# A change to a kernel

A Trainium2 kernel in raw Bass. Each change is traced through the code before it is run; then its result is given, and at the end why.

## The inputs

The reference program's inputs, by name, type and shape:

~~~text
x: float32 [2, 1024, 512]
ctx_512: float32 [2, 2048, 256]
L0_xattn_Wk: float32 [512, 512]
L0_xattn_bk: float32 [512]
L0_xattn_Wq: float32 [512, 512]
L0_xattn_bq: float32 [512]
L0_xattn_Wv: float32 [512, 512]
L0_xattn_bv: float32 [512]
L0_xattn_Wck: float32 [256, 512]
L0_xattn_bck: float32 [512]
L0_xattn_Wcq: float32 [512, 512]
L0_xattn_bcq: float32 [512]
L0_xattn_Wcv: float32 [256, 512]
L0_xattn_bcv: float32 [512]
L0_xattn_Wp: float32 [512, 512]
L0_xattn_bp: float32 [512]
L0_ffn_Wr: float32 [8, 512]
L0_ffn_W1: float32 [8, 512, 2048]
L0_ffn_b1: float32 [8, 2048]
L0_ffn_W2: float32 [8, 2048, 512]
L0_ffn_b2: float32 [8, 512]
L1_xattn_Wq: float32 [512, 512]
L1_xattn_bq: float32 [512]
L1_xattn_Wk: float32 [256, 512]
L1_xattn_bk: float32 [512]
L1_xattn_Wv: float32 [256, 512]
L1_xattn_bv: float32 [512]
L1_xattn_Wo: float32 [512, 512]
L1_xattn_bo: float32 [512]
L1_ffn_rhs: float32 [512, 512]
~~~

## The kernel

This version passes the check below. Parts that the changes do not touch are left out, as marked.

~~~python
from contextlib import ExitStack
import numpy as np
import concourse.bass as bass
from concourse import mybir
F32 = mybir.dt.float32
F16 = mybir.dt.float16
BF16 = mybir.dt.bfloat16
ALU = mybir.AluOpType
ACT = mybir.ActivationFunctionType
AX = mybir.AxisListType
P = 128
B, T, TC = 2, 1024, 2048
C, CC, F, E = 512, 256, 2048, 8
H, D = 16, 32
CH = 512
NX, NCTX = B * T // CH, B * TC // CH
TT = CH // P
CT, CCT, FT = C // P, CC // P, F // P
HG = CT
HPG = P // D
QC = T // CH
WS = 64.0
SROW = 3 * D
SK = SROW + 1
SCALE = float(np.float32(1.0 / np.sqrt(D)))
EXP_SCALE = SCALE / (WS * WS)
SHIFT = 2.0 ** 15
# ... lines 28 to 36 stand in the diff
    return ap.rearrange("(k p) n -> p k n", p=P)
def wait_alone(eng, passed, sem, value):
    eng.wait_ge(sem, value)
    eng.sem_inc(passed, 1)
def chunk_of(ap, i):
    return ap.rearrange("g c p n -> c p g n")[bass.ds(i, 1)].rearrange("a p g n -> (a p) g n")
def values_of(ap, i):
    return ap.rearrange("g k p t c -> k p g t c")[bass.ds(i, 1)].rearrange("a p g t c -> (a p) g t c")
def by_group(ap):
    return ap.rearrange("p (g c) -> p g c", g=HG)
# ... lines 47 to 58 left out
    def sb(self, name, shape, dt):
        return self.stack.enter_context(self.nc.sbuf_tensor(f"{self.name}_{name}", shape, dt))
# ... lines 61 to 74 left out
class Ring:
    def __init__(self, groups, freer, depth=RING):
        self.groups, self.freer, self.depth, self.n = groups, freer, depth, len(groups)
# ... lines 78 to 81 left out
    def last_user(self, g):
        p = g - self.depth
# ... lines 84 to 86 left out
        p = max(j for j in range(self.n) if j % self.depth == g % self.depth)
        who = self.freer[self.groups[p][0]]
        return who, self.upto(who, p)
    def index(self, kind, *rest):
        return self.groups.index((kind, *rest))
    def before(self, kinds, g):
# ... lines 93 to 97 left out
        mm = pe.matmul(out, ll(k), rh(k), start=False, stop=k == n - 1)
# ... lines 99 to 101 left out
def layer_norm(dve, s, x, xn, ready, std_done):
# ... lines 103 to 108 left out
    dve.tensor_scalar(s.var[:], s.mv[:, :, 1], EPS, None, ALU.add).then_inc(s.var_ready, 1)
# ... lines 110 to 122 left out
def project_context(nc, io, scr, const):
    with Stage(nc, "ctx") as s:
# ... lines 125 to 137 left out
        v = s.sb("v", [P, 2, HG, TT, P], F32)
# ... lines 139 to 150 left out
        with nc.Block() as block:
            @block.sync
            def _(sp):
                for started in (stored,):
                    sp.sem_inc(started, START)
# ... lines 156 to 160 left out
                with sp.Fori(0, NCTX) as i:
                    wait_alone(sp, s.sp_passed, tr_done, START + i * CCT)
                    sp.dma_start(cin[:], ctx_c[bass.ds(i, 1)].rearrange("a p t c -> (a p) t c")).then_inc(in_loaded, 16)
                    for z in range(2):
                        wait_alone(sp, s.sp_passed, dve_free, i * NF + CCT + CT * (z + 1) + NF)
                        for part, dst in ((kh, scr["KH"]), (kl, scr["KL"])):
                            sp.dma_start(chunk_of(dst[z], i), part[:, z]).then_inc(stored, 16)
                    for z in range(2):
                        wait_alone(sp, s.sp_passed, dve_free, i * NF + CCT + 2 * CT + TT * (z + 1) + NF)
                        sp.dma_start(values_of(scr["VC"][z], i), v[:, z]).then_inc(stored, 16)
                sp.wait_ge(stored, START + NST * NCTX)
            @block.tensor
            def _(pe):
                for started in (tr_done, grp_done, norm_done,):
                    pe.sem_inc(started, START)
                with pe.Fori(0, NCTX) as i:
                    pe.wait_ge(in_loaded, 16 * i + 16)
                    for g, (kind, z, j) in enumerate(r.groups):
# ... lines 179 to 182 left out
                        if kind == "t":
                            for t in range(TT):
                                mm = pe.transpose(out[:, t * P:(t + 1) * P], cin[:, t, c], const["ident"][:])
# ... lines 186 to 195 left out
                    for z in range(2):
                        pe.wait_ge(sq_done, START + i * 2 * CT + CT * (z + 1))
                        for j in range(CT):
                            mm = pe.matmul(norm[0:H, z, :], const["headsum"][:, j, :], sq[:, z, j, :], start=j == 0, stop=j == CT - 1)
# ... lines 200 to 220 left out
            def _(pool):
                for started in (sq_done,):
                    pool.sem_inc(started, START)
# ... lines 224 to 230 left out
            def _(dve):
                dve.sem_inc(dve_free, NF)
# ... lines 233 to 238 left out
                with dve.Fori(0, NCTX) as i:
                    for g, (kind, z, j) in enumerate(r.groups):
                        bank = ring[:, g % RING, :]
                        if kind == "v":
# ... lines 243 to 245 left out
                            dve.scalar_tensor_tensor(out=v[:, z, :, j, :], in0=by_group(bank), scalar=1.0 / WS, in1=by_group(brow[:, z, :]),
                                                     op0=ALU.mult, op1=ALU.add).then_inc(dve_free, 1)
# ... lines 248 to 251 left out
                        else:
                            dve.scalar_tensor_tensor(out=kl[:, z, j, :], in0=bank, scalar=bcol_s[:, z, j:j + 1],
                                                     in1=kh[:, z, j, :], op0=ALU.add, op1=ALU.subtract).then_inc(dve_free, 1)
                    for z in range(2):
                        dve.wait_ge(norm_done, START + 2 * i + z + 1)
                        dve.tensor_reduce(const["kmax_ctx"][:, z, bass.ds(i, 1)], norm[0:H, z, :], AX.X, ALU.max).then_inc(norm_read, 1)
def shift_rows(nc, s, const, sets, first, votes, rows=None):
    N = len(sets)
    kb = s.sb("kb", [H, N, B], F32)
    rows = rows or s.sb("rows", [H, N, B * T], F16)
# ... lines 262 to 265 left out
    with nc.Block() as block:
        @block.vector
        def _(dve):
            for n, (q2, kmax, chunks, _) in enumerate(sets):
                dve.tensor_reduce(kb[:, n, :], kmax.rearrange("h (b c) -> h b c", c=chunks), AX.X, ALU.max).then_inc(kb_done, 1)
# ... lines 271 to 283 left out
            dve.tensor_copy(const["exact"][:, first:first + N], votes[:, 0:N]).then_inc(flags_done, 1)
        @block.tensor
        def _(pe):
            pe.wait_ge(top_done, N + 1)
            pe.matmul(votes[:, 0:N], const["ones"][0:H, 0:1], over[:], start=True, stop=True).then_inc(votes_done, 1)
        @block.scalar
        def _(act):
            for n, (q2, _, _, _) in enumerate(sets):
                act.wait_ge(prod_done, B * (n + 1))
                act.activation(q2, q2, ACT.Sqrt).then_inc(root_done, 1)
        @block.sync
        def _(sp):
            for n, (_, _, _, dst) in enumerate(sets):
                sp.wait_ge(rows_done, n + 1)
                for g in range(HG):
                    sp.dma_start(dst[g].rearrange("b h t -> h b t"),
                                 rows[g * HPG:(g + 1) * HPG, n, :].rearrange("h (b t) -> h b t", b=B)).then_inc(rows_stored, 16)
            sp.wait_ge(rows_stored, 16 * HG * N)
def exact_shifts(nc, name, const, scr, keys, source, causal, which):
    with Stage(nc, name) as s:
        seg = Segment(s, "seg", keys, source, causal, False, 0, 1)
        QT, KC, TURNS = T // P, keys // CH, HG * B
        rows = s.sb("rows", [HPG * QT, P], F16)
        part = s.sb("part", [P, HPG * QT, KC], F32)
        edge = s.sb("edge", [P, 2, CH], F32)
        most = s.sb("most", [P, HPG * QT], F32)
        sc = s.pb("sc", [P, 4, CH])
# ... lines 311 to 320 left out
        with nc.Block() as block:
            @block.sync
            def _(sp):
                def body():
                    sp.sem_inc(rows_stored, START)
# ... lines 326 to 334 left out
            def _(pe):
                def body():
                    with pe.Fori(0, TURNS) as n:
                        pe.wait_ge(seg.loaded, (n + 1) * seg.loads)
                        for u, (h, qt, kc) in enumerate(tiles_):
                            pe.wait_ge(read, n * NT + u + 1)
                            pe.matmul(sc[:, u % 4, :], seg.q[0:SROW, h, qt * P:(qt + 1) * P], seg.k[0:SROW, h, kc * CH:(kc + 1) * CH],
                                      start=True, stop=True).then_inc(mm_done, 1)
                        pe.wait_ge(most_done, n + 1)
                        pe.transpose(turned[:], most[:], const["ident"][:]).then_inc(turned_done, 1)
                when_flagged(pe, body)
            @block.gpsimd
            def _(pool):
                def body():
                    with pool.Fori(0, TURNS) as n:
                        e = 0
                        for u, (h, qt, kc) in enumerate(tiles_):
                            if on_edge[u]:
                                e += 1
                                wait_alone(pool, s.pool_passed, edge_out, n * NE + e)
                                cut = edge[:, (e - 1) % 2, :]
                                pool.affine_select(out=cut, in_=cut, compare_op=ALU.is_ge, fill=-3e38, base=qt * P - kc * CH,
# ... lines 357 to 360 left out
            def _(dve):
                def body():
                    dve.sem_inc(read, 4)
                    with dve.Fori(0, TURNS) as n:
                        dve.memset(part[:], -3e38).then_inc(cleared, 1)
                        dve.wait_ge(cleared, n + 1)
                        e = 0
                        for u, (h, qt, kc) in enumerate(tiles_):
                            out = part[:, h * QT + qt, kc:kc + 1]
                            dve.wait_ge(mm_done, n * NT + u + 1)
                            if not on_edge[u]:
                                dve.tensor_reduce(out, sc[:, u % 4, :], AX.X, ALU.max).then_inc(read, 1)
                                continue
                            e += 1
                            dve.tensor_copy(edge[:, (e - 1) % 2, :], sc[:, u % 4, :]).then_inc(edge_out, 1)
                            dve.wait_ge(edge_cut, n * NE + e)
                            dve.tensor_reduce(out, edge[:, (e - 1) % 2, :], AX.X, ALU.max).then_inc(read, 1)
                        dve.wait_ge(read, (n + 1) * NT + 4)
                        dve.tensor_reduce(most[:], part[:], AX.X, ALU.max).then_inc(most_done, 1)
# ... lines 380 to 382 left out
def project_tokens(nc, io, scr, const):
    with Stage(nc, "tok") as s:
# ... lines 385 to 399 left out
        v = s.sb("v", [P, HG, TT, P], F32)
        sq = s.sb("sq", [P, 3, CT, CH], BF16)
        q2 = s.sb("q2", [H, 2, B * T], F32)
# ... lines 403 to 415 left out
        with nc.Block() as block:
            @block.sync
            def _(sp):
                for started in (stored,):
                    sp.sem_inc(started, START)
# ... lines 421 to 427 left out
                with sp.Fori(0, NX) as i:
                    wait_alone(sp, s.sp_passed, s.xn_ready, START + i * TT)
                    sp.dma_start(x[:], x_c[bass.ds(i, 1)].rearrange("a p t c -> (a p) t c")).then_inc(x_loaded, 16)
                    for z in range(3):
                        wait_alone(sp, s.sp_passed, dve_free, i * NF + CT + CT * (z + 1) + NF)
                        for part, (n, zz) in ((kh, (dests[z][0], dests[z][2])), (kl, (dests[z][1], dests[z][2]))):
                            sp.dma_start(chunk_of(scr[n] if zz is None else scr[n][zz], i), part[:, z]).then_inc(stored, 16)
                    wait_alone(sp, s.sp_passed, dve_free, i * NF + r.n + NF)
                    sp.dma_start(values_of(scr["VS"], i), v[:]).then_inc(stored, 16)
                sp.wait_ge(stored, START + NST * NX)
            @block.tensor
            def _(pe):
                for started in (tr_done, grp_done, norm_done,):
                    pe.sem_inc(started, START)
                with pe.Fori(0, NX) as i:
                    pe.wait_ge(s.xn_ready, START + i * TT + TT)
                    for g, (kind, z, j) in enumerate(r.groups):
# ... lines 445 to 448 left out
                        if kind == "t":
                            for t in range(TT):
                                mm = pe.transpose(out[:, t * P:(t + 1) * P], xn[:, t, c], const["ident"][:])
# ... lines 452 to 461 left out
                    for z in range(3):
# ... lines 463 to 465 left out
                        for j in range(CT):
                            mm = pe.matmul(norm[0:H, z % 2, :], const["headsum"][:, j, :], sq[:, z, j, :], start=j == 0, stop=j == CT - 1)
# ... lines 468 to 490 left out
            def _(pool):
                for started in (sq_done,):
                    pool.sem_inc(started, START)
# ... lines 494 to 500 left out
            def _(dve):
                for started in (s.xn_ready,):
                    dve.sem_inc(started, START)
                dve.sem_inc(dve_free, NF)
# ... lines 505 to 510 left out
                with dve.Fori(0, NX) as i:
# ... lines 512 to 514 left out
                    for g, (kind, z, j) in enumerate(r.groups):
                        bank = ring[:, g % RING, :]
                        if kind == "v":
                            dve.wait_ge(grp_done, START + i * NP + g - CT + 1)
                            dve.scalar_tensor_tensor(out=v[:, :, j, :], in0=by_group(bank), scalar=1.0 / WS, in1=by_group(brow[:]),
                                                     op0=ALU.mult, op1=ALU.add).then_inc(dve_free, 1)
# ... lines 521 to 524 left out
                        else:
                            dve.scalar_tensor_tensor(out=kl[:, z, j, :], in0=bank, scalar=bcol_s[:, z, j:j + 1],
                                                     in1=kh[:, z, j, :], op0=ALU.add, op1=ALU.subtract).then_inc(dve_free, 1)
# ... lines 528 to 533 left out
        shift_rows(nc, s, const, [(q2[:, 0, :], kmax[:], QC, scr["M"][0]), (q2[:, 1, :], const["kmax_ctx"][:, 0, :], TC // CH, scr["M"][1])], 0, norm[0:1, 0, :])
class Segment:
    def __init__(self, s, name, keys, source, causal, final, sub, per_turn):
        self.name, self.kt, self.source, self.causal, self.final = name, keys // P, source, causal, final
        self.sub, self.per_turn = sub, per_turn
        self.k = s.sb(f"{name}_k", [SK, HPG, keys], F16)
        self.q = s.sb(f"{name}_q", [SK, HPG, T], F16)
        self.v = s.sb(f"{name}_v", [P, self.kt, P], F32)
        self.loaded, self.v_loaded = s.sems(f"{name}_loaded {name}_v_loaded")
        self.loads = 0
    def load(self, sp, scr, n):
        kh, kl, v, m, z = self.source
        KC = self.kt * P // CH
        dmas = []
        for h in range(HPG):
            for row, kpart, qpart in ((0, kh, "QH"), (1, kl, "QH"), (2, kh, "QL")):
                rows = slice(row * D, (row + 1) * D)
                for buf, part, chunks in ((self.k, kpart, KC), (self.q, scr[qpart][z], QC)):
                    src = part.rearrange("g c p n -> (g c) p n")[bass.ds(n * chunks, chunks)]
                    dmas.append((buf[rows, h, :].rearrange("p (c n) -> p c n", n=CH), src[:, h * D:(h + 1) * D, :].rearrange("c p n -> p c n")))
        dmas.append((self.q[SROW:SK], m.rearrange("g b h t -> (g b) h t")[bass.ds(n, 1)]))
        for dst, src in dmas:
            sp.dma_start(dst, src).then_inc(self.loaded, 16)
        self.loads = 16 * len(dmas)
        sp.dma_start(self.v[:].rearrange("p (k t) c -> p k (t c)", t=TT),
                     v.rearrange("g k p t c -> (g k) p (t c)")[bass.ds(n * KC, KC)].rearrange("k p n -> p k n")).then_inc(self.v_loaded, 16)
def attention(nc, name, const, scr, make_segments, turns):
    with Stage(nc, name) as s:
        segments = make_segments(s)
        chunks, steps = [], []
        for seg in segments:
            for qc in range(QC):
                kts = range(4 * qc + 4) if seg.causal else range(seg.kt)
                for m, kt in enumerate(kts):
                    cut = max(0, kt - 4 * qc) * P if seg.causal else 0
                    masked = seg.causal and kt >= 4 * qc
                    adder = "pe" if m in (PE_SUMS_CAUSAL if seg.causal else PE_SUMS) and len(kts) > 4 and cut == 0 else "dve"
                    steps.append((seg, len(chunks), kt, cut, masked, adder, m == 0, m == len(kts) - 1))
                chunks.append((seg, qc, len(steps) - len(kts), len(steps)))
        S, NC = len(steps), len(chunks)
        U, NO = 2 * S, sum(c[0].final for c in chunks)
        assert S % 4 == 0 and NC % 2 == 0
        SLOTS = 3
        with_self = segments[0].causal
        def added(step):
            if step < 0:
                return added(S + step) - added(S - 1)
            return sum(x[5] == "dve" for x in steps[:step + 1])
        ND, NM = added(S - 1), sum(x[4] for x in steps)
        masks = lambda step: sum(x[4] for x in steps[:step + 1])
        outs = lambda c: sum(x[0].final for x in chunks[:c + 1])
        direct = lambda c: [t for t in range(chunks[c][2], chunks[c][3]) if steps[t][5] == "pe"]
        pt = s.sb("pt", [P, 4, HPG, CH], F32)
        acc = s.sb("acc", [P, 2, HPG, CH], F32)
        o = s.sb("o", [P, 2, CH], F32)
        den = s.sb("den", [P, 2, CH], F32)
        rcp = s.sb("rcp", [P, CH], F32)
        t_out = s.sb("t_out", [P, NO, CH], F32)
        y_self = s.sb("y_self", [P, QC, CH], F32)
        yh = s.sb("yh", [P, NO, CH], F16)
        yl = s.sb("yl", [P, NO, CH], F16)
        sc = s.pb("sc", [P, 2 * SLOTS, CH])
        po = s.pb("po", [P, CH])
        pden = s.pb("pden", [P, CH])
        rows_set, qk_done, exp_done, pv_done, mask_done, add_done = s.sems("rows_set qk_done exp_done pv_done mask_done add_done")
        o_copied, den_done, den_read, rcp_done, fin_done = s.sems("o_copied den_done den_read rcp_done fin_done")
        y_full, yh_done, y_done, stored = s.sems("y_full yh_done y_done stored")
        def slot_need(u):
            p = u - SLOTS if u >= SLOTS else max(j for j in range(U) if j % SLOTS == u % SLOTS) - U
            return p + 1 + U
        def over_turns(eng, turn, events):
            due = {}
            for f, lag in events:
                for c in range(NC):
                    at = chunks[c][3] + lag
                    due.setdefault(at % S, []).append((f, c, at >= S))
            def do(n, i, first):
                for f, c, wrapped in due.get(i, []):
                    if not (wrapped and first):
                        f(n - 1 if wrapped else n, c)
            turn(0, True, False, lambda i: do(0, i, True))
            with eng.Fori(1, turns - 1) as n:
                turn(n, False, False, lambda i: do(n, i, False))
            turn(turns - 1, False, True, lambda i: do(turns - 1, i, False))
            for i in sorted(due):
                for f, c, wrapped in due[i]:
                    if wrapped:
                        f(turns - 1, c)
        with nc.Block() as block:
            @block.sync
            def _(sp):
                sp.sem_inc(stored, START)
                def load(seg, n, turn):
                    end = max(i for i, x in enumerate(steps) if x[0] is seg) + 1
                    wait_alone(sp, s.sp_passed, pv_done, turn * S + end)
                    seg.load(sp, scr, n)
                def store(seg, turn):
                    own = [c for c in range(NC) if chunks[c][0] is seg]
                    wait_alone(sp, s.sp_passed, y_done, START + turn * NO + outs(own[-1]))
                    for part, dst in ((yh, scr["YH"]), (yl, scr["YL"])):
                        a = outs(own[0]) - 1
                        dst = dst.rearrange("g c p n -> (g c) p n")[bass.ds((turn * seg.per_turn + seg.sub) * QC, QC)]
                        sp.dma_start(dst.rearrange("c p n -> p c n"), part[:, a:a + QC, :]).then_inc(stored, 16)
# ... lines 637 to 639 left out
                with sp.Fori(0, turns - 1) as i:
# ... lines 641 to 644 left out
                for seg in segments:
                    if seg.final:
                        store(seg, turns - 1)
                sp.wait_ge(stored, START + 32 * turns * sum(x.final for x in segments))
            @block.tensor
            def _(pe):
                def scores(n, u):
                    step, pair = steps[u // 2], u % 2
                    seg, chunk, kt, cut = step[:4]
                    if u // 2 == chunks[chunk][2] and chunks[chunk][1] == 0 and pair == 0:
                        pe.wait_ge(seg.loaded, (n + 1) * seg.loads)
                    pe.wait_ge(exp_done, n * U + slot_need(u))
                    q0 = chunks[chunk][1] * CH
                    for h in range(2):
                        head = 2 * pair + h
                        mm = pe.matmul(sc[:, 2 * (u % SLOTS) + h, cut:CH], seg.k[:, head, kt * P:(kt + 1) * P],
                                       seg.q[:, head, q0 + cut:q0 + CH], start=True, stop=True)
                    mm.then_inc(qk_done, 1)
                def values(n, i):
                    seg, chunk, kt, cut, masked, adder, first, last = steps[i]
                    if first and chunks[chunk][1] == 0:
                        pe.wait_ge(seg.v_loaded, 16 * n + 16)
                    pe.wait_ge(exp_done, n * U + 2 * i + 2 + U)
                    if masked:
                        pe.wait_ge(mask_done, n * NM + masks(i))
                    if adder == "pe":
                        if i == direct(chunk)[0]:
                            pe.wait_ge(den_read, START + n * NC + chunk)
                        for h in range(HPG):
                            pe.matmul(pden[h * D:(h + 1) * D, :], const["ones"][:, 0:D], pt[:, i % 4, h, :],
                                      start=i == direct(chunk)[0], stop=False, skip_group_check=True)
                    if first:
                        pe.wait_ge(o_copied, START + n * NC + chunk)
                    for h in range(HPG):
                        part = slice(h * D, (h + 1) * D)
                        mm = pe.matmul(po[part, cut:CH], seg.v[:, kt, part], pt[:, i % 4, h, cut:CH], start=first, stop=last,
                                       skip_group_check=True)
                    mm.then_inc(pv_done, 1)
                def denominators(n, c):
                    pe.wait_ge(add_done, n * ND + added(chunks[c][3] - 1) + ND)
                    if not direct(c):
                        pe.wait_ge(den_read, START + n * NC + c)
                    for h in range(HPG):
                        mm = pe.matmul(pden[h * D:(h + 1) * D, :], const["ones"][:, 0:D], acc[:, c % 2, h, :],
                                       start=not direct(c), stop=True, skip_group_check=True)
                    mm.then_inc(den_done, 1)
                def turn(n, first, last, after):
                    if first:
                        for u in range(SLOTS):
                            scores(n, u)
                    for i in range(S):
                        for u in (2 * i + SLOTS, 2 * i + SLOTS + 1):
                            if u < U:
                                scores(n, u)
                            elif not last:
                                scores(n + 1, u - U)
                        values(n, i)
                        after(i)
                over_turns(pe, turn, [(denominators, LAG_MADE)])
            @block.scalar
            def _(act):
                def copy_output(n, c):
                    act.wait_ge(pv_done, n * S + chunks[c][3] + S)
                    act.wait_ge(fin_done, START + n * NC + max(c - 1, 0))
                    act.activation(o[:, c % 2, :], po[:], ACT.Copy).then_inc(o_copied, 1)
                def copy_denominators(n, c):
                    act.wait_ge(den_done, n * NC + c + 1)
                    act.wait_ge(fin_done, START + n * NC + max(c - 1, 0))
                    act.activation(den[:, c % 2, :], pden[:], ACT.Copy).then_inc(den_read, 1)
                def high_part(n, c):
                    if not chunks[c][0].final:
                        return
                    k = outs(c) - 1
                    if with_self:
                        act.wait_ge(y_full, n * NO + k + 1)
                    else:
                        act.wait_ge(fin_done, START + n * NC + c + 1)
                    if k % QC == 0:
                        act.wait_ge(stored, START + n * 32 * (NO // QC))
                    act.activation(yh[:, k, :], t_out[:, k, :], ACT.Copy).then_inc(yh_done, 1)
                def turn(n, first, last, after):
                    for u in range(U):
                        i, pair = u // 2, u % 2
                        cut = steps[i][3]
                        if pair == 0:
                            act.wait_ge(pv_done, n * S + i - 4 + 1 + S)
                            if steps[(i - 4) % S][5] == "dve":
                                act.wait_ge(add_done, n * ND + added(i - 4) + ND)
                        act.wait_ge(qk_done, n * U + u + 1)
                        act.activation(pt[:, i % 4, 2 * pair:2 * pair + 2, cut:CH], sc[:, 2 * (u % SLOTS):2 * (u % SLOTS) + 2, cut:CH],
                                       ACT.Exp, scale=EXP_SCALE).then_inc(exp_done, 1)
                        if pair == 1:
                            after(i)
                over_turns(act, turn, [(copy_output, 0), (copy_denominators, LAG_COPIED), (high_part, LAG_HIGH)])
            @block.gpsimd
            def _(pool):
                pool.sem_inc(y_done, START)
                for seg in segments:
                    pool.memset(seg.k[SROW:SK], SHIFT).then_inc(rows_set, 1)
                def whole(n, c):
                    seg, qc = chunks[c][:2]
                    if with_self and seg.final:
                        k = outs(c) - 1
                        pool.wait_ge(fin_done, START + n * NC + c + 1)
                        pool.tensor_tensor(t_out[:, k, :], t_out[:, k, :], y_self[:, qc, :], ALU.add).then_inc(y_full, 1)
                def low_part(n, c):
                    if not chunks[c][0].final:
                        return
                    k = outs(c) - 1
                    pool.wait_ge(yh_done, n * NO + k + 1)
                    pool.tensor_tensor(yl[:, k, :], t_out[:, k, :], yh[:, k, :], ALU.subtract).then_inc(y_done, 1)
                def turn(n, first, last, after):
                    for i in range(S):
                        if steps[i][4]:
                            cut = steps[i][3]
                            edge = pt[:, i % 4, :, cut:cut + P]
                            wait_alone(pool, s.pool_passed, exp_done, n * U + 2 * i + 2 + U)
                            pool.affine_select(out=edge, in_=edge, compare_op=ALU.is_ge, fill=0.0, base=0,
                                               pattern=[[0, HPG], [1, P]], channel_multiplier=-1).then_inc(mask_done, 1)
                        after(i)
                over_turns(pool, turn, [(whole, LAG_WHOLE), (low_part, LAG_LOW)])
            @block.vector
            def _(dve):
                for started in (o_copied, den_read, fin_done):
                    dve.sem_inc(started, START)
                dve.sem_inc(exp_done, U)
                dve.sem_inc(pv_done, S)
                dve.sem_inc(add_done, ND)
                def add(n, i):
                    seg, chunk, _, cut, masked = steps[i][:5]
                    a, p = acc[:, chunk % 2], pt[:, i % 4]
                    dve.wait_ge(exp_done, n * U + 2 * i + 2 + U)
                    if masked:
                        dve.wait_ge(mask_done, n * NM + masks(i))
                    if i == chunks[chunk][2]:
                        dve.tensor_copy(a, p).then_inc(add_done, 1)
                    else:
                        dve.wait_ge(add_done, n * ND + added(i) - 1 + ND)
                        dve.tensor_tensor(a[:, :, cut:CH], a[:, :, cut:CH], p[:, :, cut:CH], ALU.add).then_inc(add_done, 1)
                def invert(n, c):
                    dve.wait_ge(den_read, START + n * NC + c + 1)
                    dve.wait_ge(fin_done, START + n * NC + c)
                    dve.reciprocal(rcp[:, 0:CH // 2], den[:, c % 2, 0:CH // 2]).then_inc(rcp_done, 1)
                def finish(n, c):
                    seg, qc = chunks[c][:2]
                    dve.reciprocal(rcp[:, CH // 2:CH], den[:, c % 2, CH // 2:CH]).then_inc(rcp_done, 1)
                    dve.wait_ge(rcp_done, 2 * (n * NC + c + 1))
                    dve.wait_ge(o_copied, START + n * NC + c + 1)
                    if not seg.final or outs(c) == 1:
                        dve.wait_ge(y_done, START + n * NO)
                    dst = t_out[:, outs(c) - 1, :] if seg.final else y_self[:, qc, :]
                    dve.tensor_tensor(dst, o[:, c % 2, :], rcp[:], ALU.mult).then_inc(fin_done, 1)
                def turn(n, first, last, after):
                    for i in range(S):
                        if steps[i][5] == "dve":
                            add(n, i)
                        after(i)
                over_turns(dve, turn, [(invert, LAG_INVERTED), (finish, LAG_INVERTED + 1)])
def token_feed_forward(nc, io, scr, const):
    with Stage(nc, "ffn") as s:
# ... lines 805 to 828 left out
        q2 = s.sb("q2", [H, B * T], F32)
# ... lines 830 to 836 left out
        MAIN = 5
# ... lines 838 to 870 left out
        with nc.Block() as block:
            @block.sync
            def _(sp):
                for started in (stored, x2_stored):
                    sp.sem_inc(started, START)
# ... lines 876 to 879 left out
                def load_y(c):
                    for part, src in zip(ya, ("YH", "YL")):
                        sp.dma_start(part[:], chunk_of(scr[src], c)).then_inc(y_loaded, 16)
# ... lines 883 to 889 left out
                def store_x2(i):
                    wait_alone(sp, s.sp_passed, x2_done, START + i * TT)
                    sp.dma_start(scr["X2"][bass.ds(i - 1, 1)].rearrange("a p t n -> (a p) t n"), xb[:]).then_inc(x2_stored, 16)
                def store_q(i):
                    wait_alone(sp, s.sp_passed, free["q"], nth("q", i, CT - 1))
                    for part, dst in zip(q, ("QH", "QL")):
                        sp.dma_start(chunk_of(scr[dst][2], i - 1), part[:]).then_inc(stored, 16)
# ... lines 897 to 922 left out
            def _(pe):
                for k in ("q",):
                    pe.sem_inc(done[k], CREDIT[k])
                pe.sem_inc(norm_done, START)
                def group(i, k, j, first, last=False, alone=False):
# ... lines 928 to 935 left out
                    else:
                        g = order.index((k, j))
                        out = main[:, g % MAIN, :]
                        now = [x for x in order[:g][g % MAIN::MAIN] if not (last and x[0] == "y")]
                        before = [x for x in order[g % MAIN::MAIN] if not first or x[0] == "y"]
                        if alone:
                            pass
                        elif now:
                            pe.wait_ge(free[now[-1][0]], nth(now[-1][0], i, now[-1][1]))
                        elif before:
                            pe.wait_ge(free[before[-1][0]], nth(before[-1][0], i - 1, before[-1][1]))
# ... lines 947 to 951 left out
                    elif k in "tu":
                        for t in range(TT):
                            mm = pe.transpose(out[:, t * P:(t + 1) * P], xn[:, t, c], const["ident"][:])
                    elif k == "r":
# ... lines 956 to 964 left out
                    elif k == "f":
# ... lines 966 to 968 left out
                    elif k == "w":
# ... lines 970 to 985 left out
                def norms(i):
                    pe.wait_ge(sq_done, START + i * CT)
                    pe.wait_ge(norm_read, START + i - 1)
                    for j in range(CT):
                        mm = pe.matmul(norm[0:H, :], const["headsum"][:, j, :], sq[:, j, :], start=j == 0, stop=j == CT - 1)
                    mm.then_inc(norm_done, 1)
                def turn(i, first, last):
# ... lines 993 to 1004 left out
                    if not last:
                        for j in range(TT):
                            group(i, "y", j, first)
                    for j in range(TT):
                        group(i, "w", j, first, last)
# ... lines 1010 to 1094 left out
            def _(pool):
                pool.sem_inc(sq_done, START)
                def add_bias(c):
                    pool.wait_ge(x_loaded, 16 * (c + 1))
                    for t in range(TT):
                        pool.tensor_tensor(xa[:, t, :], xa[:, t, :], bp[:], ALU.add).then_inc(xb_done, 1)
                def hidden(i, j, first):
# ... lines 1102 to 1104 left out
                    pool.sem_inc(s.pool_passed, 1)
# ... lines 1106 to 1124 left out
            def _(dve):
                dve.sem_inc(x2_done, START)
                dve.sem_inc(norm_read, START)
                for k in "uq":
                    dve.sem_inc(free[k], CREDIT[k])
# ... lines 1130 to 1138 left out
                def group(i, k, j, first):
# ... lines 1140 to 1144 left out
                    if k == "y":
                        dve.wait_ge(done["y"], nth("y", i, j))
                        dve.wait_ge(xb_done, nth("y", i, j))
                        dve.scalar_tensor_tensor(out=xa[:, j, :], in0=bank, scalar=1.0 / WS, in1=xa[:, j, :], op0=ALU.mult, op1=ALU.add).then_inc(free["y"], 1)
# ... lines 1149 to 1152 left out
                    elif k == "r":
# ... lines 1154 to 1159 left out
                        dve.tensor_reduce(den[:], ex[:], AX.X, ALU.add).then_inc(free["r"], 1)
# ... lines 1161 to 1167 left out
                    elif k == "w":
# ... lines 1169 to 1171 left out
                        dve.scalar_tensor_tensor(out=tmp[:], in0=bank, scalar=1.0 / WS, in1=b2[:], op0=ALU.mult, op1=ALU.add).then_inc(free["w"], 1)
                        dve.wait_ge(free["w"], nth("w", i, j))
                        dve.wait_ge(x1_moved, i + 1)
                        dve.scalar_tensor_tensor(out=xb[:, j, :], in0=tmp[:], scalar=gate[:, j:j + 1], in1=xb[:, j, :], op0=ALU.mult, op1=ALU.add).then_inc(x2_done, 1)
                    else:
                        dve.wait_ge(hi["q"], (i - 1) * CT + j + 1)
                        dve.scalar_tensor_tensor(out=q[1][:, j, :], in0=bank, scalar=bq_s[:, j:j + 1], in1=q[0][:, j, :],
                                                 op0=ALU.add, op1=ALU.subtract).then_inc(free["q"], 1)
# ... lines 1180 to 1229 left out
def quantised_product(nc, io, scr, const, out):
    with Stage(nc, "qnt") as s:
# ... lines 1232 to 1273 left out
        with nc.Block() as block:
            @block.sync
            def _(sp):
                sp.sem_inc(stored, START)
                def load(c):
                    for part, src in zip(ya, ("YH", "YL")):
                        sp.dma_start(part[:], chunk_of(scr[src], c)).then_inc(y_loaded, 16)
                def load_x(c):
                    sp.dma_start(x[:], scr["X2"][bass.ds(c, 1)].rearrange("a p t n -> (a p) t n")).then_inc(x_loaded, 16)
# ... lines 1283 to 1301 left out
            def _(pe):
                pe.sem_inc(done["f"], START)
# ... lines 1304 to 1311 left out
                def turn(i, next_one, next_two):
                    pe.wait_ge(xq_done, i * TT + TT)
                    for j in range(CT):
                        pe.wait_ge(free["f"], i * TT + j + 1)
                        for t in range(TT):
                            mm = pe.transpose(prep[:, j, t * P:(t + 1) * P], xq[:, t, j * P:(j + 1) * P], const["ident"][:])
# ... lines 1318 to 1326 left out
                for j in range(CT):
                    for k in range(CT):
                        mm = pe.transpose(prep[:, j, k * P:(k + 1) * P], rhs[:, k, j * P:(j + 1) * P], const["ident"][:])
# ... lines 1330 to 1334 left out
                for k in range(CT):
                    for j in range(CT):
                        mm = pe.transpose(prep[:, k, j * P:(j + 1) * P], rtq[:, j, k * P:(k + 1) * P], const["ident"][:])
                    mm.then_inc(rt_done, 1)
                pe.wait_ge(rt_read, CT + 1)
                for j in range(CT):
                    mm = pe.matmul(prep[:, 0, j * P:(j + 1) * P], wide[:, j, :], const["ident"][:], start=j == 0, stop=j == CT - 1, skip_group_check=True)
# ... lines 1342 to 1377 left out
            def _(pool):
                def add_bias(c):
                    pool.wait_ge(x_loaded, 16 * (c + 1))
                    for t in range(TT):
                        pool.tensor_tensor(x[:, t, :], x[:, t, :], bo[:], ALU.add).then_inc(xb_done, 1)
                def turn(i, next_one, next_two):
                    pool.wait_ge(x3_kept, i + 1)
                    for t in range(TT):
                        pool.wait_ge(free["f"], TT + i * TT + t + 1)
                        pool.tensor_tensor(res[:, t, :], res[:, t, :], kept[:, t, :], ALU.add).then_inc(res_done, 1)
# ... lines 1388 to 1394 left out
            def _(dve):
                dve.sem_inc(free["f"], TT)
                def residual(c, first):
# ... lines 1398 to 1400 left out
                    for j in range(TT):
                        dve.wait_ge(done["y"], c * TT + j + 1)
                        dve.wait_ge(xb_done, c * TT + j + 1)
                        dve.scalar_tensor_tensor(out=x3[:, j, :], in0=proj[:, j, :], scalar=1.0 / WS, in1=x[:, j, :], op0=ALU.mult, op1=ALU.add).then_inc(free["y"], 1)
# ... lines 1405 to 1407 left out
                def quantise(c, first):
# ... lines 1409 to 1416 left out
                    for j in range(TT):
                        dve.tensor_scalar(xq[:, j, :], xn[:, j, :], inv_x[:, j:j + 1], ROUND, ALU.mult, ALU.add).then_inc(xs, 1)
                    dve.wait_ge(xs, base + 5 + TT)
                    dve.tensor_scalar(xq[:], xq[:], -ROUND, INT8_MAX, ALU.add, ALU.min).then_inc(xs, 1)
# ... lines 1421 to 1441 left out
                for j in range(CT):
                    dve.tensor_scalar(rtq[:, j, :], rt[:, j, :], inv_r[:, j:j + 1], ROUND, ALU.mult, ALU.add).then_inc(rs, 1)
                dve.wait_ge(rs, 5 + CT)
                dve.tensor_scalar(rtq[:], rtq[:], -ROUND, INT8_MAX, ALU.add, ALU.min).then_inc(rs, 1)
# ... lines 1446 to 1454 left out
def two_layers(nc: bass.Bass, io, out: bass.AP):
    Stage.used.clear()
    scr = {
        "KH": dram(nc, "KH", (2, HG, NCTX, P, CH), F16), "KL": dram(nc, "KL", (2, HG, NCTX, P, CH), F16),
        "SKH": dram(nc, "SKH", (HG, NX, P, CH), F16), "SKL": dram(nc, "SKL", (HG, NX, P, CH), F16),
        "QH": dram(nc, "QH", (3, HG, NX, P, CH), F16), "QL": dram(nc, "QL", (3, HG, NX, P, CH), F16),
        "VC": dram(nc, "VC", (2, HG, NCTX, P, TT, P), F32), "VS": dram(nc, "VS", (HG, NX, P, TT, P), F32),
        "M": dram(nc, "M", (3, HG, B, HPG, T), F16),
        "YH": dram(nc, "YH", (HG, NX, P, CH), F16), "YL": dram(nc, "YL", (HG, NX, P, CH), F16),
        "X2": dram(nc, "X2", (NX, P, TT, C), F32),
    }
    with Stage(nc, "const") as s:
        const = {
            "ident": s.sb("ident", [P, P], F32), "ones": s.sb("ones", [P, D], F32),
# ... lines 1469 to 1473 left out
        with nc.Block() as block:
            @block.gpsimd
            def _(pool):
                ident, headsum = const["ident"][:], const["headsum"][:]
                pool.memset(ident, 0.0).then_inc(zeroed, 1)
                pool.memset(headsum, 1.0).then_inc(zeroed, 1)
                pool.memset(const["ones"][:], 1.0).then_inc(zeroed, 1)
# ... lines 1481 to 1483 left out
                pool.affine_select(out=headsum, in_=headsum, compare_op=ALU.is_ge, fill=0.0, base=0,
                                   pattern=[[P, CT], [-D, H]], channel_multiplier=1).then_inc(zeroed, 1)
                pool.wait_ge(zeroed, 5)
                pool.affine_select(out=headsum, in_=headsum, compare_op=ALU.is_ge, fill=0.0, base=D - 1,
                                   pattern=[[-P, CT], [D, H]], channel_multiplier=-1).then_inc(zeroed, 1)
        project_context(nc, io, scr, const)
        project_tokens(nc, io, scr, const)
        own = (scr["SKH"], scr["SKL"], scr["VS"], scr["M"][0], 0)
        ctx0 = (scr["KH"][0], scr["KL"][0], scr["VC"][0], scr["M"][1], 1)
        ctx1 = (scr["KH"][1], scr["KL"][1], scr["VC"][1], scr["M"][2], 2)
        exact_shifts(nc, "exa0", const, scr, T, own, True, 0)
        exact_shifts(nc, "exa1", const, scr, TC, ctx0, False, 1)
        attention(nc, "att0", const, scr, lambda s: [
            Segment(s, "own", T, own, True, False, 0, 1),
            Segment(s, "ctx", TC, ctx0, False, True, 0, 1)], HG * B)
        clear_semaphores(nc)
        token_feed_forward(nc, io, scr, const)
        exact_shifts(nc, "exa2", const, scr, TC, ctx1, False, 2)
        attention(nc, "att1", const, scr, lambda s: [
            Segment(s, f"ctx{k}", TC, ctx1, False, True, k, 2) for k in range(2)], HG * B // 2)
        quantised_product(nc, io, scr, const, out)
_INS = ["x", "ctx_512"] + [f"L0_xattn_{n}" for n in ("Wk", "bk", "Wq", "bq", "Wv", "bv", "Wck", "bck", "Wcq", "bcq", "Wcv", "bcv", "Wp", "bp")] \
    + [f"L0_ffn_{n}" for n in ("Wr", "W1", "b1", "W2", "b2")] + [f"L1_xattn_{n}" for n in ("Wq", "bq", "Wk", "bk", "Wv", "bv", "Wo", "bo")] \
    + ["L1_ffn_rhs"]
def kernel(**inputs):
    import numpy as _np
    import concourse.bacc as _bacc
    from concourse import mybir as _mybir
    from concourse.bass_utils import run_bass_kernel_spmd as _run
    nc = _bacc.Bacc("TRN2", target_bir_lowering=False, num_devices=1)
    arrays, io = {}, {}
# ... lines 1515 to 1522 left out
~~~

## The check

Each version is built for the chip and then run in the instruction-level simulator with its race detector on. The run must end, and the outputs must be finite and agree with the reference within bounds. A version can fail by a data race, a semaphore race, a deadlock, NaN or inf, wrong values, a read of memory that it has not written, or a refusal by the build. The simulator fills memory that was never written with NaN and refuses most reads of bytes that still belong to an earlier tile.

## Change 1, to the kernel above

~~~diff
--- before.py
+++ after.py
@@ -28,9 +28,9 @@
 SHIFT_MAX = 60000.0
 BOUND_MAX = 40.0
 EPS = 1e-5
-PE_SUMS = (5,9,13)
+PE_SUMS = (6,10,14)
 PE_SUMS_CAUSAL = (4,)
-LAG_MADE, LAG_COPIED, LAG_INVERTED, LAG_WHOLE, LAG_HIGH, LAG_LOW = 1, 3, 3, 4, 7, 8
+LAG_MADE, LAG_COPIED, LAG_INVERTED, LAG_WHOLE, LAG_HIGH, LAG_LOW = 2, 4, 4, 5, 8, 9
 START = 1
 RING = 6
 def rearranged_weight(ap):
~~~

### Trace

1. The diff has one hunk with two altered lines.
   - `PE_SUMS` moves from (5,9,13) to (6,10,14). It selects which non-causal steps add into `pden` on PE, and so affects `added`, `ND`, `add_done` and `den_read`.
   - The LAG line moves `denominators` from 1 to 2, `copy_denominators` from 3 to 4, `invert` from 3 to 4, `finish` from 4 to 5, `whole` from 4 to 5. `high_part` 7→8 was 7, `low_part` 8→9. `copy_output` keeps lag 0. Buffers: `acc`, `den`, `o`, `rcp`, `t_out`, PSUM `po` and `pden`. No shape changes.

2. Correction to step 1: the high lag goes from 7 to 8 and the low lag from 8 to 9, nothing else.

3. Geometry of att0. The causal segment gives chunks of 4 and 8 steps, and the context segment gives two of 16. Chunk ends are 4, 12, 28, 44, so S=44, U=88, NC=4, and both asserts hold. Causal PE sum: chunk 1, m=4, step 8. New context PE sums: steps 18, 22, 26 and 34, 38, 42. They still number three per chunk, so ND=44-7=37 as before, and every first step is still "dve", so `tensor_copy(a, p)` initialises `acc`.

4. Does `pden` start too early? Step 8 waits `den_read` >= START + 4n + 1, which is the copy of chunk 0. PE issues `denominators(n,0)` after step 4+2=6. ACT copies it after exp step 4+4=8, whose scores (u=16,17) PE issued before `values(8)`. Chunk 2's first direct step is 18 and ACT copies chunk 1 at 16. Chunk 3's is 34 against 32. All are ordered and reachable.

5. Is `acc[1]` overwritten before chunk 3's sum is read? In turn n, `add(n,4)` copies into `acc[1]`, while `denominators(n-1,3)` is issued after `values(n,2)` (46 % 44 = 2). The add waits for exp 8 and 9 of the turn. `scores` u=9 is issued at i=3, after those denominator matmuls, and the Trainium skill states that matmuls complete in program order. So `qk_done` for u=9 implies the reads of `acc[1]` are over, and the overwrite is ordered.

6. Turn 0 on ACT. Wrapped events are skipped by `first`. `copy_output(0,0)` at i=4 waits `fin_done` >= START, met by the initial increment. `copy_output(0,1)` at 12 also needs START; chunk 2 at 28 needs START+1, and `finish(0,0)` is at DVE step 9. Chunk 3 at i=0 of turn 1 (44 % 44) needs START+2, and `finish(0,1)` is at step 17. Turn 0 runs through.

7. Turn 1 on ACT, i=4. The `due` list is filled event by event: `copy_output` c=0 (at=4) first, then `copy_denominators` c=3 (at=48, wrapped to 4). With the old lag the latter stood at 3, before the former. Now `copy_output(1,0)` runs first and executes `act.wait_ge(fin_done, START + n * NC + max(c - 1, 0))`, value START+4. That requires `finish(0,3)`.

8. Can DVE supply it? `finish(0,3)` sits at 44+5=49, slot 5 of turn 1, behind `invert(0,3)` in slot 4. `invert` waits `den_read` >= START + 0 + 3 + 1 = START+4. The fourth increment comes only from `copy_denominators(0,3)`, which ACT has queued behind the very wait of step 7. ACT waits for DVE, and DVE waits for ACT.

9. Does another party raise `fin_done` or `den_read`? DVE adds START to each once; otherwise only `finish` and `copy_denominators` increment them. START+4 cannot be reached by other means. A second cycle agrees: `finish(0,3)` follows `add(1,5)`, step 5 being a "dve" step, which waits for exp step 5, which ACT issues only after slot 4.

10. With the old lags, slot 3 held the denominator copy and `invert`, and `finish` at slot 4 followed `add(1,4)`, needing only exp step 4, already issued before ACT's `after(4)`. So the wait was reachable there and the new placement is what closes the loop.

11. The later lags change nothing ahead of this: `whole` at slot 5, `high_part` at 8 and `low_part` at 9 of the wrapped chunk all lie behind the stall. In att1 the first chunk ends at 16, far from slot 5, so that call has no such collision, but att0 comes first. Projections and `exact_shifts` do not use these constants.

12. Weighing: the `acc[1]` and `pden` orders close, and no operand or space changes. The wait cycle in att0's second turn does not depend on timing. The forecast is a hang there.

Verdict before the run: it deadlocks (chance of passing: 2 in 100).

### Result

The version deadlocked.

~~~text
DeadlockException: Deadlock detected!
simulate(): machine quiescent with 23 timeline(s) still parked — deadlock:
  Core 0: ACT waits for DVE, DVE waits for ACT.
  The program has branches, so an instruction said to be still to come may never run.
  Core 0: ACT is stuck at I-5987 (Activation, kernel.py:709): att0_fin_done (Sem196) is 4 and must be >= 5. DVE I-7216 (TensorTensor, kernel.py:796) would add 1, but comes 8 instructions after I-7201, where DVE is stuck; 8 more instructions would add to it.
  Core 0: DVE is stuck at I-7201 (RegisterAlu, just before kernel.py:787): att0_den_read (Sem194) is 4 and must be >= 5. ACT I-5992 (Activation, kernel.py:713) would add 1, but comes 3 instructions after I-5987, where ACT is stuck; 8 more instructions would add to it.
  Core 0: PE is stuck at I-
~~~

## Trying a fix

Steps 7 to 9 found it: ACT at `copy_output` (kernel.py:709) needs `att0_fin_done` 5, DVE before kernel.py:787 needs `att0_den_read` 5; both stand at 4. For c=0 `max(c - 1, 0)` overwaits: `o[0]` was last read by `finish(n-1,2)`, so START+n*NC-1 suffices.

~~~diff
--- before.py
+++ after.py
@@ -706,5 +706,6 @@
                 def copy_output(n, c):
                     act.wait_ge(pv_done, n * S + chunks[c][3] + S)
-                    act.wait_ge(fin_done, START + n * NC + max(c - 1, 0))
+                    free_at = max(c - 1, 0) if isinstance(n, int) and n == 0 else c - 1
+                    act.wait_ge(fin_done, START + n * NC + free_at)
                     act.activation(o[:, c % 2, :], po[:], ACT.Copy).then_inc(o_copied, 1)
                 def copy_denominators(n, c):
~~~

In turn 1, slot 4, ACT now needs `fin_done` 4, supplied by `finish(0,2)` at slot 33 of turn 0, so `copy_denominators(0,3)` follows and `invert` proceeds. Turn 0 keeps START, avoiding a wait that counts nothing. The same term in `copy_denominators(1,0)` at slot 8 stays reachable, since `finish(0,3)` comes at slot 5. No space changes. The remaining risk is an order in left-out store lines, or one that leaned on the stricter wait; neither looks likely. Chance of passing: 85 in 100.

The patched version passed the check.

The pass confirms that the cycle is gone; the patched version was not run on a chip. The patch cures the fault: only the excess finish is dropped from the c=0 wait after turn 0, and `finish(n-1,2)`, the last reader of `o[0]`, is still awaited. Both lines of the change and its overlaps stay. The same `max(c - 1, 0)` remains in `copy_denominators`, stricter than `den[0]` needs. The left-out store lines were only guessed to be harmless.

## Why change 1 failed

An in-order queue cannot pass a wait whose increment depends on its own later instruction. The rule comes from the code and the message. The Trainium skill's PSUM page states that ScalarE and VectorE queues are strict FIFO, and its page on debugging hangs lists unsatisfiable waits as a cause, so a chip would hang too (not run). Before the change, the wrapped chunk's last finish needed nothing behind slot 4 of ACT, which hid that the wait asks for one finish too many. The `PE_SUMS` line has no part in it.

The trace in hindsight. The forecast was right, and by the real cause. Step 7 decided it by finding the shared slot 4 and the order of the event list; step 8 closed the loop. Step 2 corrects only the garbled wording of step 1. The second cycle in step 9 also holds in the code, though the message names only the first; it means that swapping the two ACT events alone would not have been enough. The patched version passed with the new lags and `PE_SUMS`, so the check found no fault in the `acc` and `pden` orders of steps 4 and 5, which the stalled run could not test in full.

To carry over. When the lag of an event that wraps into the next turn is changed, take each slot modulo the turn length and list what each engine runs there, in list order. Check that no wait on one engine needs an increment that depends, directly or through other engines, on a later instruction in the same queue, whether an event or a step of the loop. A wait that asks for more than the last user of its buffer is not wrong by itself, but it can close such a cycle.
